# Start-up preparation spread over the engines and moved off the critical path, with the info/mask projection placed in two partition halves of PSUM

A Trainium2 kernel in raw Bass, reviewed for correctness before it was run.

## The reference

~~~python
import numpy as np
import jax
import jax.numpy as jnp
def _softmax(x, axis=-1):
    return jax.nn.softmax(x, axis=axis)
def _gelu(x):
    return jax.nn.gelu(x, approximate=True)
def _silu(x):
    return jax.nn.silu(x)
def _sigmoid(x):
    return jax.nn.sigmoid(x)
def _layernorm(x, axis=-1, eps=1e-05):
    m = jnp.mean(x, axis=axis, keepdims=True)
    v = jnp.var(x, axis=axis, keepdims=True)
    return (x - m) / jnp.sqrt(v + eps)
def _scatter_add(tgt, idx, src, axis=0):
    return tgt.at[idx].add(src)
def _segment_sum(src, seg, n):
    return jax.ops.segment_sum(src, seg, n)
kernel_name = 'mk_conv_attn_hybrid_d2_conv_nchw256_r4_91917a'
def setup_inputs(seed: int=0):
    np.random.seed(seed)
    _w = jnp.asarray
    def _rec_inputs():
        import jax
        import jax.numpy as jnp
        _gk = jax.random.key(seed)
        x = 7.22e-05 + 1 * jax.random.normal(jax.random.fold_in(_gk, 1), (32, 64, 32, 32), jnp.float32)
        return x
    x = _rec_inputs()
    def _L0_conv_setup():
        import jax, jax.numpy as jnp
        import numpy as np
        B, C, H, W = (32, 64, 32, 32)
        IC, MC, OC = (16, 16, 64)
        key = jax.random.key(seed)
        k = jax.random.split(key, 7)
        s = 1.0 / np.sqrt(C)
        s2 = 1.0 / np.sqrt(IC * MC)
        return {'x': jax.random.normal(k[0], (B, C, H, W), dtype=jnp.float32), 'info_w': jax.random.uniform(k[1], (IC, C), jnp.float32, -s, s), 'info_b': jax.random.uniform(k[2], (IC,), jnp.float32, -s, s), 'mask_w': jax.random.uniform(k[3], (MC, C), jnp.float32, -s, s), 'mask_b': jax.random.uniform(k[4], (MC,), jnp.float32, -s, s), 'out_w': jax.random.uniform(k[5], (OC, IC * MC), jnp.float32, -s2, s2), 'out_b': jax.random.uniform(k[6], (OC,), jnp.float32, -s2, s2)}
    _L0_conv_all = _L0_conv_setup()
    _L0_conv_in = {k: v for k, v in _L0_conv_all.items() if k in ('info_w', 'info_b', 'mask_w', 'mask_b', 'out_w', 'out_b')}
    del _L0_conv_all
    def _L1_attn_setup():
        import jax, jax.numpy as jnp
        import numpy as np
        NHEAD = 8
        ATT_EPS = 1e-06
        LN_EPS = 1e-05
        def _layernorm(x, g, b):
            mu = jnp.mean(x, axis=-1, keepdims=True)
            var = jnp.mean(jnp.square(x - mu), axis=-1, keepdims=True)
            return (x - mu) * jax.lax.rsqrt(var + LN_EPS) * g + b
        key = jax.random.key(seed)
        ks = jax.random.split(key, 7)
        N, L, C = (4, 4096, 64)
        s = 1.0 / np.sqrt(C)
        return {'x': jax.random.normal(ks[0], (N, L, C), jnp.float32), 'Wq': jax.random.normal(ks[1], (C, C), jnp.float32) * s, 'Wk': jax.random.normal(ks[2], (C, C), jnp.float32) * s, 'Wv': jax.random.normal(ks[3], (C, C), jnp.float32) * s, 'Wm': jax.random.normal(ks[4], (C, C), jnp.float32) * s, 'W1': jax.random.normal(ks[5], (2 * C, 2 * C), jnp.float32) * (1.0 / np.sqrt(2 * C)), 'W2': jax.random.normal(ks[6], (2 * C, C), jnp.float32) * (1.0 / np.sqrt(2 * C)), 'g1': jnp.ones((C,), jnp.float32), 'b1': jnp.zeros((C,), jnp.float32), 'g2': jnp.ones((C,), jnp.float32), 'b2': jnp.zeros((C,), jnp.float32)}
    _L1_attn_all = _L1_attn_setup()
    _L1_attn_in = {k: v for k, v in _L1_attn_all.items() if k in ('Wq', 'Wk', 'Wv', 'Wm', 'W1', 'W2', 'g1', 'b1', 'g2', 'b2')}
    del _L1_attn_all
    def _L1_ffn_setup():
        import jax, jax.numpy as jnp
        import numpy as np
        B, T, D, H, E = (16, 1024, 64, 128, 8)
        key = jax.random.key(seed)
        ks = jax.random.split(key, 5)
        x = jax.random.normal(ks[0], (B, T, D), dtype=jnp.float32)
        gate_w = jax.random.normal(ks[1], (D, E), dtype=jnp.float32) * 0.02
        gate_b = jnp.zeros((E,), dtype=jnp.float32)
        W1 = jax.random.normal(ks[2], (E, D, H), dtype=jnp.float32) * 0.02
        b1 = jnp.zeros((E, H), dtype=jnp.float32)
        W2 = jax.random.normal(ks[3], (E, H, D), dtype=jnp.float32) * 0.02
        b2 = jnp.zeros((E, D), dtype=jnp.float32)
        return {'x': x, 'gate_w': gate_w, 'gate_b': gate_b, 'W1': W1, 'b1': b1, 'W2': W2, 'b2': b2}
    _L1_ffn_all = _L1_ffn_setup()
    _L1_ffn_in = {k: v for k, v in _L1_ffn_all.items() if k in ('gate_w', 'gate_b', 'W1', 'b1', 'W2', 'b2')}
    del _L1_ffn_all
    return {'x': x, 'L0_conv_info_w': _L0_conv_in['info_w'], 'L0_conv_info_b': _L0_conv_in['info_b'], 'L0_conv_mask_w': _L0_conv_in['mask_w'], 'L0_conv_mask_b': _L0_conv_in['mask_b'], 'L0_conv_out_w': _L0_conv_in['out_w'], 'L0_conv_out_b': _L0_conv_in['out_b'], 'L1_attn_Wq': _L1_attn_in['Wq'], 'L1_attn_Wk': _L1_attn_in['Wk'], 'L1_attn_Wv': _L1_attn_in['Wv'], 'L1_attn_Wm': _L1_attn_in['Wm'], 'L1_attn_W1': _L1_attn_in['W1'], 'L1_attn_W2': _L1_attn_in['W2'], 'L1_attn_g1': _L1_attn_in['g1'], 'L1_attn_b1': _L1_attn_in['b1'], 'L1_attn_g2': _L1_attn_in['g2'], 'L1_attn_b2': _L1_attn_in['b2'], 'L1_ffn_gate_w': _L1_ffn_in['gate_w'], 'L1_ffn_gate_b': _L1_ffn_in['gate_b'], 'L1_ffn_W1': _L1_ffn_in['W1'], 'L1_ffn_b1': _L1_ffn_in['b1'], 'L1_ffn_W2': _L1_ffn_in['W2'], 'L1_ffn_b2': _L1_ffn_in['b2']}
def reference(x, L0_conv_info_w, L0_conv_info_b, L0_conv_mask_w, L0_conv_mask_b, L0_conv_out_w, L0_conv_out_b, L1_attn_Wq, L1_attn_Wk, L1_attn_Wv, L1_attn_Wm, L1_attn_W1, L1_attn_W2, L1_attn_g1, L1_attn_b1, L1_attn_g2, L1_attn_b2, L1_ffn_gate_w, L1_ffn_gate_b, L1_ffn_W1, L1_ffn_b1, L1_ffn_W2, L1_ffn_b2):
    import jax
    import jax.numpy as jnp
    def _L0_conv_ref(x, info_w, info_b, mask_w, mask_b, out_w, out_b):
        import jax, jax.numpy as jnp
        import numpy as np
        B, C, H, W = (32, 64, 32, 32)
        IC, MC, OC = (16, 16, 64)
        info = jax.nn.relu(jnp.einsum('ic,bchw->bihw', info_w, x) + info_b[None, :, None, None])
        mask = jax.nn.sigmoid(jnp.einsum('mc,bchw->bmhw', mask_w, x) + mask_b[None, :, None, None])
        expanded = (mask[:, :, None, :, :] * info[:, None, :, :, :]).reshape(x.shape[0], MC * IC, x.shape[2], x.shape[3])
        out = jax.nn.relu(jnp.einsum('oe,behw->bohw', out_w, expanded) + out_b[None, :, None, None])
        return out
    def _L1_attn_ref(x, Wq, Wk, Wv, Wm, W1, W2, g1, b1, g2, b2):
        import jax, jax.numpy as jnp
        import numpy as np
        NHEAD = 8
        ATT_EPS = 1e-06
        LN_EPS = 1e-05
        def _layernorm(x, g, b):
            mu = jnp.mean(x, axis=-1, keepdims=True)
            var = jnp.mean(jnp.square(x - mu), axis=-1, keepdims=True)
            return (x - mu) * jax.lax.rsqrt(var + LN_EPS) * g + b
        N, L, C = x.shape
        H = NHEAD
        D = C // H
        q = (x @ Wq).reshape(N, L, H, D)
        k = (x @ Wk).reshape(N, L, H, D)
        v = (x @ Wv).reshape(N, L, H, D)
        Q = jax.nn.elu(q) + 1.0
        K = jax.nn.elu(k) + 1.0
        v = v / L
        KV = jnp.einsum('nshd,nshv->nhdv', K, v)
        Z = 1.0 / (jnp.einsum('nlhd,nhd->nlh', Q, K.sum(axis=1)) + ATT_EPS)
        msg = jnp.einsum('nlhd,nhdv,nlh->nlhv', Q, KV, Z) * L
        msg = msg.reshape(N, L, C) @ Wm
        msg = _layernorm(msg, g1, b1)
        h = jnp.concatenate([x, msg], axis=-1) @ W1
        h = jax.nn.relu(h) @ W2
        msg = _layernorm(h, g2, b2)
        return x + msg
    def _L1_ffn_ref(x, gate_w, gate_b, W1, b1, W2, b2):
        import jax, jax.numpy as jnp
        import numpy as np
        B, T, D, H, E = (16, 1024, 64, 128, 8)
        Bb, Tt, Dd = x.shape
        Ee = gate_w.shape[1]
        xf = x.reshape(-1, Dd)
        N = xf.shape[0]
        logits = xf @ gate_w + gate_b
        probs = jax.nn.softmax(logits, axis=-1)
        top2_vals, top2_idx = jax.lax.top_k(probs, 2)
        cw = jnp.zeros((N, Ee), dtype=xf.dtype).at[jnp.arange(N)[:, None], top2_idx].add(top2_vals)
        def step(acc, params):
            w1, bb1, w2, bb2, we = params
            h = jax.nn.gelu(xf @ w1 + bb1, approximate=False)
            y = h @ w2 + bb2
            return (acc + we[:, None] * y, None)
        out, _ = jax.lax.scan(step, jnp.zeros_like(xf), (W1, b1, W2, b2, cw.T))
        return out.reshape(Bb, Tt, Dd)
    def _gn(v, G=32, eps=1e-05):
        B_, C_, H_, W_ = v.shape
        g = v.reshape(B_, G, C_ // G, H_, W_)
        m = jnp.mean(g, axis=(2, 3, 4), keepdims=True)
        s = jnp.var(g, axis=(2, 3, 4), keepdims=True)
        return ((g - m) / jnp.sqrt(s + eps)).reshape(v.shape)
    def _ln_c(v, eps=1e-06):
        m = jnp.mean(v, axis=1, keepdims=True)
        s = jnp.var(v, axis=1, keepdims=True)
        return (v - m) / jnp.sqrt(s + eps)
    def _ln_t(v, eps=1e-05):
        m = jnp.mean(v, axis=-1, keepdims=True)
        s = jnp.var(v, axis=-1, keepdims=True)
        return (v - m) / jnp.sqrt(s + eps)
    def _to_tokens(v):
        B_, C_, H_, W_ = v.shape
        return v.reshape(B_, C_, H_ * W_).transpose(0, 2, 1)
    def _from_tokens(t, like):
        B_, C_, H_, W_ = like.shape
        return t.transpose(0, 2, 1).reshape(B_, C_, H_, W_)
    x = x + _L0_conv_ref(_gn(x), L0_conv_info_w, L0_conv_info_b, L0_conv_mask_w, L0_conv_mask_b, L0_conv_out_w, L0_conv_out_b)
    t = _to_tokens(x)
    t = t + _L1_attn_ref(_ln_t(t), L1_attn_Wq, L1_attn_Wk, L1_attn_Wv, L1_attn_Wm, L1_attn_W1, L1_attn_W2, L1_attn_g1, L1_attn_b1, L1_attn_g2, L1_attn_b2)
    t = t + _L1_ffn_ref(_ln_t(t), L1_ffn_gate_w, L1_ffn_gate_b, L1_ffn_W1, L1_ffn_b1, L1_ffn_W2, L1_ffn_b2)
    x = _from_tokens(t, x)
    return x
_drawn_inputs = setup_inputs
def setup_inputs(seed=0):
    import zlib
    import numpy as np
    out = dict(_drawn_inputs(seed))
    spreads = {'L1_attn_g1': (1.0, 0.2),
     'L1_attn_b1': (0.0, 0.1),
     'L1_attn_g2': (1.0, 0.2),
     'L1_attn_b2': (0.0, 0.1),
     'L1_ffn_gate_b': (0.0, 0.8),
     'L1_ffn_b1': (0.0, 0.8),
     'L1_ffn_b2': (0.0, 0.8)}
    factors = {'L0_conv_mask_w': 2.686, 'L1_ffn_gate_w': 6.185, 'L1_ffn_W1': 8.0, 'L1_ffn_W2': 8.0}
    for name, (base, spread) in spreads.items():
        noise = np.random.default_rng([zlib.crc32(name.encode()), seed]).standard_normal(out[name].shape)
        drawn = base * np.exp(spread * noise) if base else spread * noise
        out[name] = jnp.asarray(drawn.astype(out[name].dtype))
    for name, factor in factors.items():
        out[name] = (out[name] * factor).astype(out[name].dtype)
    return out
~~~

## The kernel before

This version passed the check below.

Parts that the change does not touch are left out, as marked.

~~~python
from contextlib import ExitStack
import numpy as np
import concourse.bass as bass
from concourse import mybir
F32 = mybir.dt.float32
F32R = mybir.dt.float32r
I32 = mybir.dt.int32
ALU = mybir.AluOpType
ACT = mybir.ActivationFunctionType
AX_X = mybir.AxisListType.X
P = 128
C = 64
IMGS = 32
T = 1024
PAIRS = IMGS // 2
G = 2
GROUPS = PAIRS // G
CH = 512
NCH = T // CH
TB = T // P
IC = 16
E = 8
HD = 8
HID = 128
EP = E // 2
CH_UNITS = 2 * EP * 2
US = G * CH_UNITS
VW = P + 2
LN_EPS = 1e-5
ATT_EPS = 1e-6
LNS = 4
COLS = {}
# ... lines 33 to 40 left out
NW = _at
B_IM, B_OUT, G1, B1, G2, B2, B1E, B2E = 0, 1, 2, 3, 4, 5, 8, 16
NREP = 6
NSEL = 2 * EP
NORMS = 2 * TB
FAR = 1e30
HEADS = P // HD
RSQRT_GUESS = float(0x5F3759DF - 0x400000 - 0x80000000)
SCHEDULE = [
# ... lines 50 to 60 left out
CHAIN_STEPS = (1 + LNS) * 11
ROUTER_STEPS = 14
ROUTER = ("gates", "gate_exp", "choose_1", "choose_2", "gate_rows", "first_unit")
assert sum(n for _, n in SCHEDULE) == US
TAIL = sum(n for _, n in SCHEDULE[:[name for name, _ in SCHEDULE].index("first_unit")])
def build(nc, x, wpack, w1e, reps, out):
    xd = x.rearrange("(n two) c t -> n (two c) t", two=2)
    od = out.rearrange("(n two) c t -> n (two c) t", two=2)
    with ExitStack() as ctx:
        def sb(name, shape, dt=F32):
            return ctx.enter_context(nc.sbuf_tensor(name, shape, dt))
        def sem(name):
            return ctx.enter_context(nc.semaphore(name))
        def sems(name):
            return [sem(f"{name}{g}") for g in range(G)]
        W = sb("W", [P, NW])
        X = sb("X", [P, G, T])
        XB = sb("XB", [P, 2, G, T])
        XN = sb("XN", [P, G, T])
        T1 = sb("T1", [P, G, T])
        T2 = sb("T2", [P, G, T])
        BIG = sb("BIG", [P, G, 4, T])
        IM = sb("IM", [P, G, T], F32R)
        S = sb("S", [P, 2, G, 2, T], F32R)
        CT = sb("CT", [P, 2, G, T], F32R)
        RT = sb("RT", [P, G, 5 * P + NORMS])
        CHL = sb("CHL", [P, G, 2, P])
        KVM = sb("KVM", [P, G, P])
        KS = sb("KS", [P, G, HEADS])
        RZ = sb("RZ", [P, G, TB, HEADS])
        SM = sb("SM", [P, 4, G, NORMS])
        H = sb("H", [P, 2, 2, CH])
        ACC = sb("ACC", [P, G, 2, T])
        TM = sb("TM", [P, 2, CH])
        CW = sb("CW", [P, 2, CH])
        WMC = sb("WMC", [P, P])
        W2C = sb("W2C", [P, C])
        W1G = sb("W1G", [P, HID])
        BH = sb("BH", [P, 1])
        BT = sb("BT", [P, 1])
        WEH = sb("WEH", [P, E, HID], F32R)
        WEL = sb("WEL", [P, E, HID], F32R)
        REP = sb("REP", [P, NREP + NSEL, P], F32R)
        ST = sb("ST", [P, G, 32])
        def psum(name, columns):
            return ctx.enter_context(nc.psum_tensor(name, [P, columns], F32))
        R = [psum(f"R{s}", T) for s in range(G)]
        HP = [psum(f"HP{e}", CH) for e in range(2)]
        YC = [psum(f"YC{k}", CH) for k in range(2)]
        def w(name, rows=slice(0, P)):
            a, n = COLS[name]
            return W[rows, a:a + n]
        def col(k, rows=slice(0, P)):
            a = COLS["cols"][0] + k
            return W[rows, a:a + 1]
        XR = XN[:, :, :].bitcast(F32R)
        def half(c):
            return slice(c * CH, (c + 1) * CH)
        def token_blocks(c):
            return slice(c * TB // NCH, (c + 1) * TB // NCH)
        def img(k):
            return slice(k * C, (k + 1) * C)
        Q = [BIG[:, s, 0, :] for s in range(G)]
        K = [BIG[:, s, 1, :] for s in range(G)]
        V = [BIG[:, s, 2:4, :].rearrange("p a t -> p (a t)")[:, 0:TB * VW].rearrange("p (j c) -> p j c", c=VW)
             for s in range(G)]
        U = [[BIG[:, s, k, :] for k in range(2)] for s in range(G)]
        HA = [[BIG[:, s, 2 + k, :] for k in range(2)] for s in range(G)]
        w_in = sem("w_in")
        ct_zero = sem("ct_zero")
        prep_split = sem("prep_split")
        prep_pe = sem("prep_pe")
        prep_done = sem("prep_done")
        x_in = sems("x_in")
        gn_part = sem("gn_part")
        gn_stat = sem("gn_stat")
        gn_dev = sem("gn_dev")
        gn_avg = sem("gn_avg")
        gn_var = sem("gn_var")
        gn_done = sem("gn_done")
        im_ps = sem("im_ps")
        im_act = sem("im_act")
        hl_high = sem("hl_high")
# ... lines 144 to 206 left out
        PIECES = [(s, c) for s in range(G) for c in range(NCH)]
        def nth(n, s, c=None):
            if c is None:
                return (n - 1) * G + s + 1
            return ((n - 1) * G + s) * NCH + c + 1
        LAST = NCH - 1
        def unit(u):
            return u // CH_UNITS, u // (2 * EP) % 2, u // 2 % EP, u % 2
        ADDS = US // EP * (EP - 1)
# ... lines 216 to 221 left out
        def turn(a, b, c, par, parts):
# ... lines 223 to 226 left out
            if b is not None:
                ends, started = parts(None, b, par)
                stages["finish_0"] = ends.get("finish_0")
                router, _ = parts(b, None, 1 - par)
                stages.update((name, router.get(name)) for name in ROUTER)
            if a is not None:
                dense, _ = parts(a, None, par)
                stages.update((name, f) for name, f in dense.items()
                              if name not in ROUTER and not name.startswith("finish"))
            u = US - TAIL
            for name, units in SCHEDULE:
# ... lines 238 to 246 left out
        def turns(eng, parts, apart=0):
            turn(0, None, None, 0, parts)
            turn(1, 0, None, 1, parts)
            with eng.Fori(0, GROUPS // 2 - 1 - apart) as i:
                turn(i * 2 + 2, i * 2 + 1, i * 2, 0, parts)
                turn(i * 2 + 3, i * 2 + 2, i * 2 + 1, 1, parts)
            for a in range(GROUPS - 2 * apart, GROUPS):
                turn(a, a - 1, a - 2, a % 2, parts)
            turn(None, GROUPS - 1, GROUPS - 2, 0, parts)
            turn(None, None, GROUPS - 1, 1, parts)
        def exists(g):
            return not isinstance(g, int) or 0 <= g < GROUPS
        block = ctx.enter_context(nc.Block())
        @block.sync
        def _(sp):
            sp.dma_start(W[:, :], wpack).then_inc(w_in, 16)
            sp.dma_start(BIG[:, 0, 0, :], w1e).then_inc(w_in, 16)
            sp.dma_start(BIG[:, 0, 1:3, :].rearrange("p a t -> p (a t)")[:, 0:(NREP + NSEL) * P],
                         reps).then_inc(w_in, 16)
            for s in range(G):
                sp.dma_start(X[:, s, :], xd[s]).then_inc(x_in[s], 16)
            def parts(a, b, par):
                def message_norm():
                    for s in range(G):
                        sp.wait_ge(msg_norm, nth(a + 1, s, LAST))
                        for k in range(2):
                            sp.dma_start(U[s][k][0:C, :], XN[img(k), s, :]).then_inc(u_in[s], 16)
                            sp.dma_start(U[s][k][C:P, :], T2[img(k), s, :]).then_inc(u_in[s], 16)
                def next_input():
                    if isinstance(a, int) and a == GROUPS - 1:
                        return
                    for s in range(G):
                        sp.wait_ge(xs_done, nth(a + 1, s))
                        sp.dma_start(X[:, s, :], xd[a * G + G + s]).then_inc(x_in[s], 16)
                def expert_input():
                    for s in range(G):
                        sp.wait_ge(sp_low, nth(a + 1, s, LAST))
                        for k in range(2):
                            sp.dma_start(S[0:C, par, s, k, :].bitcast(F32), XN[img(k), s, :])\
                                .then_inc(s_in[s], 16)
                            sp.dma_start(S[C:P, par, s, k, :].bitcast(F32), T2[img(k), s, :])\
                                .then_inc(s_in[s], 16)
                def gate_weights():
                    sp.wait_ge(cwt_done, a + 1)
                    for s in range(G):
                        for part in range(2):
                            sp.dma_start(CT[16 * part:16 * part + 16, par, s, :].bitcast(F32),
                                         CHL[:, s, part, :]).then_inc(ct_in[s], 16)
                def store(s):
                    sp.wait_ge(fin_done, (b * G + s + 1) * NCH)
                    sp.dma_start(od[b * G + s], XB[:, 1 - par, s, :]).then_inc(out_done[s], 16)
                return {"features_1": next_input, "features_2": message_norm,
                                  "features_4": expert_input, "gate_rows": gate_weights, "finish_0": lambda: store(0),
                                  "finish_1": lambda: store(1)}, lambda u: None
            turns(sp, parts, apart=1)
            for s in range(G):
                sp.wait_ge(out_done[s], GROUPS * 16)
        @block.tensor
        def _(pe):
            mm = nc.tensor.matmul
            pe.wait_ge(w_in, 48)
            mm(R[0][:, 0:P], w("wm_t"), w("center"), start=True, stop=True)
            mm(R[0][:, CH:CH + C], w("w2_t"), w("center")[:, 0:C], start=True, stop=True)
            mm(R[1][:, 0:1], w("w1"), col(B1), start=True, stop=True).then_inc(prep_pe, 1)
            pe.wait_ge(prep_done, 1)
            def parts(a, b, par):
                def group_stats():
                    for s in range(G):
                        pe.wait_ge(gn_stat, nth(a + 1, s))
                        if exists(a - 1):
                            pe.wait_ge(lg_done, nth(a, s))
                        mm(R[s][:, 0:2], w("pairavg"), ST[:, s, 12:14], start=True, stop=True).then_inc(gn_avg, 1)
                def info_mask():
                    for s, c in PIECES:
                        pe.wait_ge(gn_done, nth(a + 1, s))
                        mm(R[s][0:C, half(c)], w("wim"), XN[:, s, half(c)], start=True, stop=True).then_inc(im_ps, 1)
                def replicate(n):
                    for s, c in PIECES:
                        if n == 0:
                            pe.wait_ge(hl_done, nth(a + 1, s, c))
                            if exists(a - 1):
                                pe.wait_ge(cwt_done, a)
                        elif n % 3 == 1:
                            pe.wait_ge(ir_done, nth(a * 2 + n // 3 + 1, s, c))
                        else:
                            pe.wait_ge(prod_done, nth(a * 4 + (n + 1) // 3 + n // 3, s, c))
                        mm(R[s][:, half(c)], REP[:, n, :], IM[:, s, half(c)], start=True, stop=True).then_inc(rep_ps, 1)
                def conv_out():
                    for s, c in PIECES:
                        pe.wait_ge(prod_done, nth(a * 4 + 4, s, c))
                        for h in range(2):
                            for k in range(2):
                                last = mm(R[s][img(k), half(c)], w("ow")[:, C * h:C * h + C],
                                          BIG[:, s, 2 * k + h, half(c)], start=(h == 0), stop=(h == 1))
                        last.then_inc(oc_ps, 1)
                def blocks(c):
                    return range(c * TB // NCH, (c + 1) * TB // NCH)
                def tokens(s, c, src):
                    for j in blocks(c):
                        last = nc.tensor.transpose(R[s][:, P * j:P * j + P], src[:, s, P * j:P * j + P], w("ident"))
                    return last
                def centre_1():
                    for s, c in PIECES:
                        pe.wait_ge(x1_done, nth(a + 1, s, c))
                        if exists(a - 2):
                            pe.wait_ge(fin_done, nth(a - 1, 1, LAST))
                        by_token(s, c, X, w("center")).then_inc(ln_ps, 1)
                def features(k):
                    for s, c in PIECES:
                        pe.wait_ge(ln_tok, nth(a * LNS + k, s, c))
                        tokens(s, c, T1).then_inc(ln_back, 1)
                def query():
                    for s, c in PIECES:
                        pe.wait_ge(xb_part, nth(a + 1, s, c))
                        mm(R[s][:, half(c)], w("wq"), XN[:, s, half(c)], start=True, stop=True).then_inc(qk_ps, 1)
                def by_token(s, c, src, weights):
                    for j in blocks(c):
# ... lines 364 to 366 left out
                def key():
                    for s, c in PIECES:
                        pe.wait_ge(qk_done, nth(a * 2 + 1, s, c))
                        by_token(s, c, XN, w("wk")).then_inc(qk_ps, 1)
                def value():
                    for s, c in PIECES:
                        pe.wait_ge(qk_done, nth(a * 2 + 2, s, c))
                        by_token(s, c, XN, w("wv")).then_inc(v_ps, 1)
                def key_value():
                    for s in range(G):
# ... lines 377 to 401 left out
                def message():
                    for s, c in PIECES:
                        pe.wait_ge(att_done, nth(a + 1, s, c))
                        by_token(s, c, T1, WMC[:, :]).then_inc(ln_ps, 1)
                def hidden(k):
                    for s, c in PIECES:
# ... lines 408 to 420 left out
                def tokens_3():
                    for s, c in PIECES:
                        pe.wait_ge(y2_done, nth(a + 1, s, c))
                        tokens(s, c, T1).then_inc(ln_ps, 1)
                def centre_4():
                    for s, c in PIECES:
                        pe.wait_ge(x2_done, nth(a + 1, s, c))
                        if exists(a - 1):
                            pe.wait_ge(fin_done, nth(a, 0, LAST))
                        by_token(s, c, XB[:, par, :, :], w("center")).then_inc(ln_ps, 1)
                def gates():
                    for s, c in PIECES:
# ... lines 433 to 454 left out
                def gate_weights(u):
# ... lines 456 to 460 left out
                    mm(YC[u % 2][:, :], REP[:, NREP + k * EP + ep, :], CT[:, 1 - par, s, half(c)],
                       start=True, stop=True).then_inc(cwb_ps, 1)
                def expert(u):
                    s, k, ep, c = unit(u)
# ... lines 465 to 476 left out
                def finish(s):
                    pe.wait_ge(comb_done, b * US + (s + 1) * CH_UNITS)
                    pe.wait_ge(acc_done, b * ADDS + adds((s + 1) * CH_UNITS))
                    if exists(b + 1 + s):
                        pe.wait_ge(oc_act if s else x2_done, nth(b + 2 + s, 0, LAST))
                    for c in range(NCH):
                        for k in range(2):
                            last = mm(R[0][img(k), half(c)], w("fold"), ACC[:, s, k, half(c)], start=True, stop=True)
                        last.then_inc(fin_ps, 1)
                return {
                    "group_stats": group_stats, "info_mask": info_mask,
                    "info_0": lambda: replicate(0), "low_0": lambda: replicate(1),
# ... lines 489 to 494 left out
                    "message": message, "features_2": lambda: features(2),
                    "hidden_0": lambda: hidden(0), "hidden_1": lambda: hidden(1),
                    "hidden_out": hidden_out, "tokens_3": tokens_3,
                    "features_3": lambda: features(3), "centre_4": centre_4,
                    "features_4": lambda: features(4), "gates": gates, "gate_rows": gate_rows,
                    "first_unit": lambda: hidden_layers(a, par, 0),
                    "finish_0": lambda: finish(0), "finish_1": lambda: finish(1),
                }, expert
            turns(pe, parts)
        @block.scalar
        def _(act):
            f = nc.scalar.activation
            act.wait_ge(w_in, 48)
            f(BT[:, :], col(B_IM), ACT.Copy, scale=0.5).then_inc(prep_split, 1)
            act.wait_ge(prep_done, 1)
            act.wait_ge(prep_split, 1)
            def parts(a, b, par):
                def info_mask():
                    for s, c in PIECES:
                        act.wait_ge(im_ps, nth(a + 1, s, c))
                        f(T1[0:32, s, half(c)], R[s][0:32, half(c)], ACT.Relu, bias=col(B_IM, slice(0, 32)))
                        f(T1[32:64, s, half(c)], R[s][32:64, half(c)], ACT.Tanh, bias=BT[32:64, :], scale=0.5)\
                            .then_inc(im_act, 1)
                def info(k):
                    for s, c in PIECES:
                        act.wait_ge(rep_ps, nth(a * NREP + 3 * k + 1, s, c))
                        f(T2[:, s, half(c)], R[s][:, half(c)], ACT.Copy).then_inc(ir_done, 1)
                def conv_out():
                    for s, c in PIECES:
                        act.wait_ge(oc_ps, nth(a + 1, s, c))
                        f(T1[:, s, half(c)], R[s][:, half(c)], ACT.Relu, bias=col(B_OUT), scale=0.5).then_inc(oc_act, 1)
                def square(k):
                    for s, c in PIECES:
                        act.wait_ge(ln_ps, nth(a * LNS + k, s, c))
                        f(T2[:, s, half(c)], R[s][:, half(c)], ACT.Square).then_inc(ln_sq, 1)
                def features_1():
                    for s, c in PIECES:
                        act.wait_ge(ln_back, nth(a * LNS + 1, s, c))
                        f(XN[:, s, half(c)], R[s][:, half(c)], ACT.Copy)
                        if c == 0 and exists(a - 2):
                            act.wait_ge(out_done[s], a * 16 - 16)
                        f(XB[:, par, s, half(c)], R[s][:, half(c)], ACT.Identity, bias=col(B2)).then_inc(xb_part, 1)
                def features_4():
                    copy_out(ln_back, a * LNS + 4, T1, xf_done)
                    for s, c in PIECES:
                        act.wait_ge(xf_done, nth(a + 1, s, c))
                        f(XR[:, s, half(c)], T1[:, s, half(c)], ACT.Copy).then_inc(sp_high, 1)
                def copy_out(ready, n, dst, done):
                    for s, c in PIECES:
                        act.wait_ge(ready, nth(n, s, c))
                        f(dst[:, s, half(c)], R[s][:, half(c)], ACT.Copy).then_inc(done, 1)
                def exponential(n):
                    for s, c in PIECES:
                        act.wait_ge(qk_ps, nth(a * 2 + n, s, c))
                        f(T1[:, s, half(c)], R[s][:, half(c)], ACT.Exp).then_inc(qk_exp, 1)
                def value():
                    for s, c in PIECES:
                        act.wait_ge(v_ps, nth(a + 1, s, c))
                        f(V[s][:, token_blocks(c), 0:P], R[s][:, half(c)].rearrange("p (j c) -> p j c", c=P),
                          ACT.Copy).then_inc(v_done, 1)
                def hidden(k):
                    for s, c in PIECES:
                        act.wait_ge(h_ps, nth(a * 2 + k + 1, s, c))
                        f(HA[s][k][:, half(c)], R[s][:, half(c)], ACT.Relu, bias=BH[:, :]).then_inc(h_done, 1)
                def exponential_of_gates():
                    act.wait_ge(lg_shifted, a + 1)
                    f(gt(1), gt(0), ACT.Exp).then_inc(gate_exp, 1)
                def gelu(g, u):
                    ep = unit(u)[2]
                    for e in range(2):
                        act.wait_ge(l1_ps, (g * US + u) * 2 + e + 1)
                        f(H[:, u % 2, e, :], HP[e][:, :], ACT.Gelu, bias=col(B1E + 2 * ep + e))\
                            .then_inc(gelu_done, 1)
                def gate_weights(u):
                    if u >= 2 or not (isinstance(b, int) and b == 0):
                        act.wait_ge(comb_done, b * US + u - 1)
                    act.wait_ge(cwb_ps, b * US + u + 1)
                    f(CW[:, u % 2, :], YC[u % 2][:, :], ACT.Copy).then_inc(cwb_done, 1)
                def expert(u):
                    if u == 0:
                        gate_weights(0)
                    if u + 1 < US:
                        gelu(b, u + 1)
                        gate_weights(u + 1)
                return {
                    "info_mask": info_mask, "info_0": lambda: info(0), "info_1": lambda: info(1),
                    "conv_out": conv_out, "centre_1": lambda: square(1), "features_1": features_1,
                    "query": lambda: exponential(1), "key": lambda: exponential(2), "value": value,
                    "attended": lambda: copy_out(att_ps, a + 1, T1, att_done),
                    "message": lambda: square(2),
                    "features_2": lambda: copy_out(ln_back, a * LNS + 2, T2, msg_norm),
                    "hidden_0": lambda: hidden(0), "hidden_1": lambda: hidden(1),
                    "hidden_out": lambda: copy_out(y2_ps, a + 1, T1, y2_done),
                    "tokens_3": lambda: square(3), "centre_4": lambda: square(4),
                    "features_4": features_4,
                    "gate_exp": exponential_of_gates, "first_unit": lambda: gelu(a, 0),
                }, expert
            turns(act, parts)
        @block.gpsimd
        def _(pool):
            nc.gpsimd.memset(CT[:, :, :, :].bitcast(F32), 0.0).then_inc(ct_zero, 1)
            def parts(a, b, par):
                def residual():
                    for s in range(G):
                        pool.wait_ge(xb_part, nth(a + 1, s, LAST))
                        nc.gpsimd.tensor_tensor(XB[:, par, s, :], XB[:, par, s, :], X[:, s, :], ALU.add)\
                            .then_inc(xs_done, 1)
                def expert(u):
                    s, k, ep, c = unit(u)
                    if ep:
                        pool.wait_ge(comb_done, b * US + u + 1)
                        acc = ACC[:, s, k, half(c)]
                        nc.gpsimd.tensor_tensor(acc, TM[:, u % 2, :], acc, ALU.add).then_inc(acc_done, 1)
                return {"features_1": residual}, expert
            turns(pool, parts)
        @block.vector
        def _(dve):
            v = nc.vector
            dve.wait_ge(w_in, 48)
            raw = BIG[:, 0, 0, :].rearrange("p (e h) -> p e h", h=HID)
            v.tensor_copy(WEH[:, :, :], raw).then_inc(dve_prep, 1)
            v.tensor_copy(REP[:, :, :], BIG[:, 0, 1:3, :].rearrange("p a t -> p (a t)")
                          [:, 0:(NREP + NSEL) * P].rearrange("p (n c) -> p n c", c=P)).then_inc(dve_prep, 1)
            dve.wait_ge(dve_prep, 1)
            v.tensor_tensor(WEL[:, :, :], raw, WEH[:, :, :].bitcast(F32), ALU.subtract).then_inc(dve_prep, 1)
            v.tensor_scalar(W1G[:, :], w("w1"), col(G1), None, ALU.mult).then_inc(dve_prep, 1)
            dve.wait_ge(prep_pe, 1)
            v.tensor_copy(WMC[:, :], R[0][:, 0:P]).then_inc(dve_prep, 1)
            v.tensor_copy(W2C[:, :], R[0][:, CH:CH + C]).then_inc(dve_prep, 1)
            v.tensor_copy(BH[:, :], R[1][:, 0:1]).then_inc(dve_prep, 1)
            dve.wait_ge(dve_prep, 7)
            dve.wait_ge(ct_zero, 1)
            v.memset(ST[:, 0, 30:31], 0.0).then_inc(prep_done, 1)
            def parts(a, b, par):
                steps = {chain: 0, router: 0}
                def link(ins, signal=chain, per_group=CHAIN_STEPS):
                    steps[signal] += 1
                    ins.then_inc(signal, 1)
                    dve.wait_ge(signal, a * per_group + steps[signal])
                def rlink(ins):
                    link(ins, router, ROUTER_STEPS)
                def rsqrt(n):
                    hz, t, y = (SM[:, k, :, 0:n] for k in (1, 2, 3))
                    link(v.tensor_scalar(y.bitcast(I32), hz.bitcast(I32), -0.5, RSQRT_GUESS, ALU.mult, ALU.add))
                    for _ in range(3):
                        link(v.tensor_tensor(t, y, y, ALU.mult))
                        link(v.tensor_tensor(t, t, hz, ALU.mult))
                        link(v.scalar_tensor_tensor(out=y, in0=t, scalar=-1.5, in1=y, op0=ALU.add, op1=ALU.mult))
                def channel_stats():
                    for s in range(G):
                        dve.wait_ge(x_in[s], a * 16 + 16)
                        for c in range(NCH):
                            ins = v.bn_stats(ST[:, s, 6 * c:6 * c + 6], X[:, s, half(c)])
                        ins.then_inc(gn_part, 1)
                    for s in range(G):
                        dve.wait_ge(gn_part, nth(a + 1, s))
                        v.memset(ST[:, s, 31:32], 0.0)
                        v.bn_aggr(ST[:, s, 12:14], ST[:, s, 0:12]).then_inc(gn_stat, 1)
                def group_stats():
                    for s in range(G):
                        dve.wait_ge(gn_avg, nth(a + 1, s))
                        dve.wait_ge(gn_stat, nth(a + 1, s))
                        v.tensor_tensor(ST[:, s, 14:15], ST[:, s, 12:13], R[s][:, 0:1], ALU.subtract)\
                            .then_inc(gn_dev, 1)
                    for s in range(G):
                        dve.wait_ge(gn_dev, nth(a + 1, s))
                        v.scalar_tensor_tensor(out=SM[:, 0, s, 0:1], in0=ST[:, s, 14:15], scalar=ST[:, s, 14:15],
                                               in1=R[s][:, 1:2], op0=ALU.mult, op1=ALU.add).then_inc(gn_var, 1)
                    dve.wait_ge(gn_var, nth(a + 1, G - 1))
                    link(v.tensor_scalar(SM[:, 1, :, 0:1], SM[:, 0, :, 0:1], LN_EPS, 0.5, ALU.add, ALU.mult))
                    rsqrt(1)
                def group_norm():
                    for s in range(G):
                        if exists(a - 1):
                            dve.wait_ge(s_in[s], a * 64)
                        v.tensor_scalar(XN[:, s, :], X[:, s, :], R[s][:, 0:1], SM[:, 3, s, 0:1],
                                        ALU.subtract, ALU.mult).then_inc(gn_done, 1)
                def info_mask():
                    for s, c in PIECES:
                        dve.wait_ge(im_act, nth(a + 1, s, c))
                        high = IM[0:C, s, half(c)]
                        v.tensor_copy(high, T1[0:C, s, half(c)]).then_inc(hl_high, 1)
                        dve.wait_ge(hl_high, nth(a + 1, s, c))
                        v.tensor_tensor(IM[C:P, s, half(c)], T1[0:C, s, half(c)], high.bitcast(F32),
                                        ALU.subtract).then_inc(hl_done, 1)
                def product(k, h):
                    for s, c in PIECES:
                        if h == 0:
                            dve.wait_ge(ir_done, nth(a * 2 + k + 1, s, c))
                        dve.wait_ge(rep_ps, nth(a * NREP + 3 * k + h + 2, s, c))
                        v.scalar_tensor_tensor(out=BIG[:, s, 2 * k + h, half(c)], in0=R[s][:, half(c)], scalar=1.0,
                                               in1=T2[:, s, half(c)], op0=ALU.add, op1=ALU.mult)\
# ... lines 687 to 702 left out
                def rstd(k):
# ... lines 704 to 706 left out
                    rsqrt(NORMS)
                def scale(s):
                    for c in range(NCH):
                        v.tensor_tensor(norms(T1[:, s, half(c)]), norms(R[s][:, half(c)]),
                                        SM[:, 3, s, some_norms(c)].unsqueeze(2)
                                        .broadcast_to([P, NORMS // NCH, C]), ALU.mult).then_inc(ln_tok, 1)
                def elu_plus_one(n, dst):
                    for s, c in PIECES:
                        dve.wait_ge(qk_exp, nth(a * 2 + n, s, c))
                        v.tensor_scalar(T1[:, s, half(c)], T1[:, s, half(c)], 1.0, None, ALU.min).then_inc(qk_min, 1)
                    for s, c in PIECES:
                        dve.wait_ge(qk_min, nth(a * 2 + n, s, c))
# ... lines 719 to 727 left out
                def denominator():
                    for s in range(G):
                        dve.wait_ge(den_ps, nth(a + 1, s))
                        v.tensor_scalar(RZ[:, s, :, :], R[s][:, 0:TB * HEADS].rearrange("p (j h) -> p j h", h=HEADS),
                                        ATT_EPS, None, ALU.add).then_inc(den_eps, 1)
                    for s in range(G):
                        dve.wait_ge(den_eps, nth(a + 1, s))
                        v.reciprocal(RZ[:, s, :, :], RZ[:, s, :, :]).then_inc(den_done, 1)
                def numerator():
                    for s, c in PIECES:
# ... lines 738 to 740 left out
                        v.tensor_tensor(T2[:, s, half(c)].rearrange("p (h d) -> p h d", d=HD),
                                        R[s][:, half(c)].rearrange("p (h d) -> p h d", d=HD),
                                        RZ[:, s, token_blocks(c), :].rearrange("p j h -> p (j h)").unsqueeze(2)
                                        .broadcast_to([P, TB * HEADS // NCH, HD]), ALU.mult).then_inc(msg_done, 1)
                def features_3():
                    for s, c in PIECES:
# ... lines 747 to 805 left out
                def expert(u):
# ... lines 807 to 812 left out
                    v.scalar_tensor_tensor(out=dst, in0=YC[u % 2][:, :], scalar=col(B2E + ep), in1=CW[:, u % 2, :],
                                           op0=ALU.add, op1=ALU.mult).then_inc(comb_done, 1)
                def finish(s):
                    for c in range(NCH):
# ... lines 817 to 837 left out
def kernel(**inputs):
# ... lines 839 to 841 left out
    wp = np.zeros((P, NW), np.float32)
    def put(name, a, rows=0, at=0):
        a = np.atleast_2d(a)
        c = COLS[name][0] + at
        wp[rows:rows + a.shape[0], c:c + a.shape[1]] = a
    info, mask, ow = f("L0_conv_info_w"), f("L0_conv_mask_w"), f("L0_conv_out_w")
    wm, w1, w2 = f("L1_attn_Wm"), f("L1_attn_W1"), f("L1_attn_W2")
    centre = np.eye(C, dtype=np.float32) - np.float32(1 / C)
    for k in range(2):
        r = k * C
        put("wim", info.T, r, IC * k)
        put("wim", mask.T, r, 2 * IC + IC * k)
        put("center", centre, r, r)
        put("mean", np.full((C, C), 1 / C, np.float32), r, r)
        put("wq", f("L1_attn_Wq"), r, r)
        put("wk", f("L1_attn_Wk"), r, r)
        put("wv", f("L1_attn_Wv"), r, r)
        put("wm_t", wm.T, r, r)
        put("gw", f("L1_ffn_gate_w"), r, E * k)
        put("fold", np.eye(C, dtype=np.float32), r)
        put("cols", f("L0_conv_info_b")[:, None], IC * k, B_IM)
        put("cols", f("L0_conv_mask_b")[:, None], 2 * IC + IC * k, B_IM)
        put("cols", f("L0_conv_out_b")[:, None], r, B_OUT)
        put("cols", f("L1_attn_g2")[:, None], r, G2)
        put("cols", f("L1_attn_b2")[:, None], r, B2)
    for h in range(2):
        put("ow", ow.T[P * h:P * h + P], 0, C * h)
    put("w1", w1)
    put("w2_t", w2.T)
    put("headmask", np.kron(np.eye(P // HD), np.ones((HD, HD))).astype(np.float32))
    put("pairavg", np.kron(np.eye(C), np.full((2, 2), 0.5)).astype(np.float32))
    put("ident", np.eye(P, dtype=np.float32))
    put("cols", np.ones((C, 1), np.float32), 0, G1)
    put("cols", f("L1_attn_g1")[:, None], C, G1)
    put("cols", f("L1_attn_b1")[:, None], C, B1)
    put("gb", np.broadcast_to(np.tile(f("L1_ffn_gate_b"), 2 * TB), (P, 2 * TB * E)))
    put("rank", np.broadcast_to(np.tile(np.arange(E, 0, -1, dtype=np.float32), 2 * TB), (P, 2 * TB * E)))
    we1, we2 = f("L1_ffn_W1"), f("L1_ffn_W2")
    for e in range(E):
        put("w2e", we2[e], 0, C * e)
        put("cols", f("L1_ffn_b1")[e][:, None], 0, B1E + e)
        put("cols", f("L1_ffn_b2")[e][:, None], C * (e % 2), B2E + e // 2)
    w1e = np.concatenate([we1.transpose(1, 0, 2).reshape(C, E * HID)] * 2, axis=0)
    reps = np.zeros((P, NREP + NSEL, P), np.float32)
    for k in range(2):
        for part in range(2):
            for o in range(P):
                reps[C * part + IC * k + o % IC, 3 * k, o] = 1
                for h in range(2):
                    reps[C * part + 2 * IC + IC * k + o // IC + HD * h, 3 * k + 1 + h, o] = 1
                for ep in range(EP):
                    reps[16 * part + E * k + 2 * ep + o // C, NREP + EP * k + ep, o] = 1
# ... lines 894 to 897 left out
    aps = [nc.dram_tensor(n, a.shape, F32, kind="ExternalInput").ap() for n, a in arrays.items()]
    out = nc.dram_tensor("out", (IMGS, C, T), F32, kind="ExternalOutput").ap()
# ... lines 900 to 903 left out
~~~

## The change

The kernel used to hold TensorE, ScalarE and VectorE until all constants were loaded and prepared. The new version loads the first inputs before the weights, gives the replication and expert weights their own semaphore, and splits the preparation: ScalarE rounds REP and WEH, GpSimd forms WEL, and VectorE folds the attention weights after its first channel statistics. TensorE does its preparatory products in a YC bank so that R is free for group 0, and it waits for the prepared weights only before the first replication. The info/mask projection of the second token half now lands on partitions 64 to 127, with the biases duplicated there.

~~~diff
--- before.py
+++ after.py
@@ -112,8 +112,10 @@
             return W[rows, a:a + n]
         def col(k, rows=slice(0, P)):
             a = COLS["cols"][0] + k
             return W[rows, a:a + 1]
+        raw_w1e = BIG[:, 0, 0, :]
+        raw_reps = BIG[:, 0, 1:3, :].rearrange("p a t -> p (a t)")[:, 0:(NREP + NSEL) * P]
         XR = XN[:, :, :].bitcast(F32R)
         def half(c):
             return slice(c * CH, (c + 1) * CH)
         def token_blocks(c):
@@ -126,10 +128,11 @@
              for s in range(G)]
         U = [[BIG[:, s, k, :] for k in range(2)] for s in range(G)]
         HA = [[BIG[:, s, 2 + k, :] for k in range(2)] for s in range(G)]
         w_in = sem("w_in")
+        r_in = sem("r_in")
         ct_zero = sem("ct_zero")
-        prep_split = sem("prep_split")
+        act_prep = sem("act_prep")
         prep_pe = sem("prep_pe")
         prep_done = sem("prep_done")
         x_in = sems("x_in")
         gn_part = sem("gn_part")
@@ -255,17 +258,18 @@
             turn(None, GROUPS - 1, GROUPS - 2, 0, parts)
             turn(None, None, GROUPS - 1, 1, parts)
         def exists(g):
             return not isinstance(g, int) or 0 <= g < GROUPS
+        def starting(a):
+            return isinstance(a, int) and a == 0
         block = ctx.enter_context(nc.Block())
         @block.sync
         def _(sp):
-            sp.dma_start(W[:, :], wpack).then_inc(w_in, 16)
-            sp.dma_start(BIG[:, 0, 0, :], w1e).then_inc(w_in, 16)
-            sp.dma_start(BIG[:, 0, 1:3, :].rearrange("p a t -> p (a t)")[:, 0:(NREP + NSEL) * P],
-                         reps).then_inc(w_in, 16)
             for s in range(G):
                 sp.dma_start(X[:, s, :], xd[s]).then_inc(x_in[s], 16)
+            sp.dma_start(W[:, :], wpack).then_inc(w_in, 16)
+            sp.dma_start(raw_reps, reps).then_inc(r_in, 16)
+            sp.dma_start(raw_w1e, w1e).then_inc(r_in, 16)
             def parts(a, b, par):
                 def message_norm():
                     for s in range(G):
                         sp.wait_ge(msg_norm, nth(a + 1, s, LAST))
@@ -303,25 +307,28 @@
                 sp.wait_ge(out_done[s], GROUPS * 16)
         @block.tensor
         def _(pe):
             mm = nc.tensor.matmul
-            pe.wait_ge(w_in, 48)
-            mm(R[0][:, 0:P], w("wm_t"), w("center"), start=True, stop=True)
-            mm(R[0][:, CH:CH + C], w("w2_t"), w("center")[:, 0:C], start=True, stop=True)
-            mm(R[1][:, 0:1], w("w1"), col(B1), start=True, stop=True).then_inc(prep_pe, 1)
-            pe.wait_ge(prep_done, 1)
+            pe.wait_ge(w_in, 16)
+            mm(YC[0][:, 0:P], w("wm_t"), w("center"), start=True, stop=True)
+            mm(YC[0][:, P:P + C], w("w2_t"), w("center")[:, 0:C], start=True, stop=True)
+            mm(YC[0][:, P + C:P + C + 1], w("w1"), col(B1), start=True, stop=True).then_inc(prep_pe, 1)
             def parts(a, b, par):
                 def group_stats():
                     for s in range(G):
                         pe.wait_ge(gn_stat, nth(a + 1, s))
                         if exists(a - 1):
                             pe.wait_ge(lg_done, nth(a, s))
                         mm(R[s][:, 0:2], w("pairavg"), ST[:, s, 12:14], start=True, stop=True).then_inc(gn_avg, 1)
                 def info_mask():
-                    for s, c in PIECES:
+                    for s in range(G):
                         pe.wait_ge(gn_done, nth(a + 1, s))
-                        mm(R[s][0:C, half(c)], w("wim"), XN[:, s, half(c)], start=True, stop=True).then_inc(im_ps, 1)
+                        for c in range(NCH):
+                            mm(R[s][img(c), half(c)], w("wim"), XN[:, s, half(c)], start=True, stop=True)\
+                                .then_inc(im_ps, 1)
                 def replicate(n):
+                    if n == 0 and starting(a):
+                        pe.wait_ge(prep_done, 2)
                     for s, c in PIECES:
                         if n == 0:
                             pe.wait_ge(hl_done, nth(a + 1, s, c))
                             if exists(a - 1):
@@ -503,18 +510,21 @@
             turns(pe, parts)
         @block.scalar
         def _(act):
             f = nc.scalar.activation
-            act.wait_ge(w_in, 48)
-            f(BT[:, :], col(B_IM), ACT.Copy, scale=0.5).then_inc(prep_split, 1)
-            act.wait_ge(prep_done, 1)
-            act.wait_ge(prep_split, 1)
+            act.wait_ge(w_in, 16)
+            f(BT[:, :], col(B_IM), ACT.Copy, scale=0.5).then_inc(act_prep, 1)
+            act.wait_ge(r_in, 32)
+            f(REP[:, :, :], raw_reps.rearrange("p (n c) -> p n c", c=P), ACT.Copy).then_inc(act_prep, 1)
+            f(WEH[:, :, :], raw_w1e.rearrange("p (e h) -> p e h", h=HID), ACT.Copy).then_inc(act_prep, 1)
+            act.wait_ge(act_prep, 1)
             def parts(a, b, par):
                 def info_mask():
                     for s, c in PIECES:
                         act.wait_ge(im_ps, nth(a + 1, s, c))
-                        f(T1[0:32, s, half(c)], R[s][0:32, half(c)], ACT.Relu, bias=col(B_IM, slice(0, 32)))
-                        f(T1[32:64, s, half(c)], R[s][32:64, half(c)], ACT.Tanh, bias=BT[32:64, :], scale=0.5)\
+                        info, mask = slice(C * c, C * c + 32), slice(C * c + 32, C * c + 64)
+                        f(T1[0:32, s, half(c)], R[s][info, half(c)], ACT.Relu, bias=col(B_IM, info))
+                        f(T1[32:64, s, half(c)], R[s][mask, half(c)], ACT.Tanh, bias=BT[mask, :], scale=0.5)\
                             .then_inc(im_act, 1)
                 def info(k):
                     for s, c in PIECES:
                         act.wait_ge(rep_ps, nth(a * NREP + 3 * k + 1, s, c))
@@ -592,8 +602,11 @@
             turns(act, parts)
         @block.gpsimd
         def _(pool):
             nc.gpsimd.memset(CT[:, :, :, :].bitcast(F32), 0.0).then_inc(ct_zero, 1)
+            pool.wait_ge(act_prep, 3)
+            nc.gpsimd.tensor_tensor(WEL[:, :, :], raw_w1e.rearrange("p (e h) -> p e h", h=HID),
+                                    WEH[:, :, :].bitcast(F32), ALU.subtract).then_inc(prep_done, 1)
             def parts(a, b, par):
                 def residual():
                     for s in range(G):
                         pool.wait_ge(xb_part, nth(a + 1, s, LAST))
@@ -609,23 +622,18 @@
             turns(pool, parts)
         @block.vector
         def _(dve):
             v = nc.vector
-            dve.wait_ge(w_in, 48)
-            raw = BIG[:, 0, 0, :].rearrange("p (e h) -> p e h", h=HID)
-            v.tensor_copy(WEH[:, :, :], raw).then_inc(dve_prep, 1)
-            v.tensor_copy(REP[:, :, :], BIG[:, 0, 1:3, :].rearrange("p a t -> p (a t)")
-                          [:, 0:(NREP + NSEL) * P].rearrange("p (n c) -> p n c", c=P)).then_inc(dve_prep, 1)
-            dve.wait_ge(dve_prep, 1)
-            v.tensor_tensor(WEL[:, :, :], raw, WEH[:, :, :].bitcast(F32), ALU.subtract).then_inc(dve_prep, 1)
-            v.tensor_scalar(W1G[:, :], w("w1"), col(G1), None, ALU.mult).then_inc(dve_prep, 1)
-            dve.wait_ge(prep_pe, 1)
-            v.tensor_copy(WMC[:, :], R[0][:, 0:P]).then_inc(dve_prep, 1)
-            v.tensor_copy(W2C[:, :], R[0][:, CH:CH + C]).then_inc(dve_prep, 1)
-            v.tensor_copy(BH[:, :], R[1][:, 0:1]).then_inc(dve_prep, 1)
-            dve.wait_ge(dve_prep, 7)
-            dve.wait_ge(ct_zero, 1)
-            v.memset(ST[:, 0, 30:31], 0.0).then_inc(prep_done, 1)
+            def prepare():
+                dve.wait_ge(w_in, 16)
+                v.tensor_scalar(W1G[:, :], w("w1"), col(G1), None, ALU.mult).then_inc(dve_prep, 1)
+                dve.wait_ge(prep_pe, 1)
+                v.tensor_copy(WMC[:, :], YC[0][:, 0:P]).then_inc(dve_prep, 1)
+                v.tensor_copy(W2C[:, :], YC[0][:, P:P + C]).then_inc(dve_prep, 1)
+                v.tensor_copy(BH[:, :], YC[0][:, P + C:P + C + 1]).then_inc(dve_prep, 1)
+                dve.wait_ge(dve_prep, 4)
+                dve.wait_ge(ct_zero, 1)
+                v.memset(ST[:, 0, 30:31], 0.0).then_inc(prep_done, 1)
             def parts(a, b, par):
                 steps = {chain: 0, router: 0}
                 def link(ins, signal=chain, per_group=CHAIN_STEPS):
                     steps[signal] += 1
@@ -649,8 +657,10 @@
                     for s in range(G):
                         dve.wait_ge(gn_part, nth(a + 1, s))
                         v.memset(ST[:, s, 31:32], 0.0)
                         v.bn_aggr(ST[:, s, 12:14], ST[:, s, 0:12]).then_inc(gn_stat, 1)
+                    if starting(a):
+                        prepare()
                 def group_stats():
                     for s in range(G):
                         dve.wait_ge(gn_avg, nth(a + 1, s))
                         dve.wait_ge(gn_stat, nth(a + 1, s))
@@ -858,10 +868,11 @@
         put("wv", f("L1_attn_Wv"), r, r)
         put("wm_t", wm.T, r, r)
         put("gw", f("L1_ffn_gate_w"), r, E * k)
         put("fold", np.eye(C, dtype=np.float32), r)
-        put("cols", f("L0_conv_info_b")[:, None], IC * k, B_IM)
-        put("cols", f("L0_conv_mask_b")[:, None], 2 * IC + IC * k, B_IM)
+        for c in range(NCH):
+            put("cols", f("L0_conv_info_b")[:, None], C * c + IC * k, B_IM)
+            put("cols", f("L0_conv_mask_b")[:, None], C * c + 2 * IC + IC * k, B_IM)
         put("cols", f("L0_conv_out_b")[:, None], r, B_OUT)
         put("cols", f("L1_attn_g2")[:, None], r, G2)
         put("cols", f("L1_attn_b2")[:, None], r, B2)
     for h in range(2):
~~~

## The check

The check is the build for the chip, then a run in the instruction-level simulator with its race detector on. The run must end, and the outputs must be finite and agree with the reference within bounds. The ways it can end:

A. it passes
B. a data race: two accesses to the same memory (SBUF, PSUM or DRAM) that nothing orders, a PSUM bank conflict among them
C. a semaphore race: a wait that different increments can meet, or an increment or clear that is not ordered with a wait and can change what the wait sees
D. deadlock or hang: instructions wait on each other for ever, whether the build finds the cycle, the simulator stops, or the run times out
E. NaN or inf turns up in an output or on the way
F. wrong values: finite, but they differ from the reference by more than the check allows
G. a read of memory that was never written or still holds another tile's data, or an access out of bounds
H. the build refuses the kernel: no space, an operand or instruction that the hardware rules do not allow, or a check of the builder such as low-precision accumulation
I. the chip stops the program with an error

## The review, before the run

**Raw weights in BIG.**
- SP loads `raw_reps` and `raw_w1e` under `r_in`, 16 each. ScalarE waits `r_in, 32`, which needs both.
- ScalarE's three increments of `act_prep` are BT, REP and WEH. GpSimd waits 3, so its reads of `raw_w1e` and WEH follow the load and the rounding.
- The first overwrite of BIG is `product(0, 0)`. It waits `rep_ps` from replication 1, which TensorE issues after `pe.wait_ge(prep_done, 2)`. That wait covers GpSimd's read and, through `act_prep`, both ScalarE reads.

**`prep_done`.** It gets one increment from GpSimd (WEL) and one from the VectorE memset. The only remaining wait is for 2, so both are required and their order is irrelevant. `starting(a)` is true only for the integer 0. Both the replication and `channel_stats` are dense stages, so each addition runs once, in the first turn. The router call `parts(0, None, 0)` picks neither.

**Counts.**
- `w_in` has one DMA, and three waits for 16.
- `dve_prep` is W1G, WMC, W2C and BH, with a wait for 4.
- `act.wait_ge(act_prep, 1)` is met by the in-order first increment, BT. The old VectorE code used the same pattern.

**YC[0].** Three `start=True` products share one bank, at columns 0–127, 128–191 and 192. Each later start clears the written bits but not the data; the Trainium skill's PSUM page says unwritten bytes stay readable. None of the three accumulates onto another. VectorE reads after `prep_pe`, which the last product raises. The next writer of YC[0] is the expert code, after TensorE has passed `prep_done, 2`.

**Dropped ScalarE wait.** ScalarE no longer waits for `prep_done`, yet it reads BH in `hidden`. That read follows `h_ps`, raised by TensorE after its `prep_done` wait, so it is ordered. BT has its own wait. W is covered by `w_in` on TensorE, ScalarE and VectorE. VectorE's `channel_stats` runs before its `w_in` wait but touches only X and ST.

**CT.** The zeroing is ordered by `ct_zero` into VectorE. VectorE then orders TensorE through `prep_done`, and the DMAs through `cwt_done`.

**Deadlock.** GpSimd needs ScalarE, and ScalarE needs only DMAs. `prepare` needs DMAs, TensorE's first products and the CT memset. TensorE's group statistics need only `gn_stat`, which is raised before `prepare`. There is no cycle.

**Info/mask layout.**
- Piece c goes to `R[s][img(c), half(c)]`. The `wim` output is 64 rows, so c=1 fills 64–127 of the second bank. `conv_out` already writes such a slice.
- ScalarE reads 64–95 and 96–127 and writes T1 0–31 and 32–63. Biases sit at `C * c + IC * k` and `C * c + 2 * IC + IC * k`, so rows 64–127 of `B_IM` and of BT hold the right values. Bias and input partitions agree.
- VectorE already moves rows 0–63 to 64–127 for IM, so a quadrant shift is not new to the kernel.
- Replication overwrites each half only after `hl_done` for that piece.

**Earlier users of R.** `group_stats` waits `lg_done`. `cwt_done` is waited for in replication 0, not in `info_mask`, and the body of `gate_rows` is not shown. CHL uses all 128 partitions per image pair, so a transposed gate block should span 0–127. Such a block would have met the old writes at 0–63. The order that protected the old version should therefore still hold.

**Numerics.** The ScalarE copy to F32R is already used for XR. The GpSimd subtract makes the same low part as before; any difference in rounding falls on an already small residue.

**Least trust.** The GpSimd `tensor_tensor` writing an F32R output is the weakest place, since the visible code has no earlier case and even bitcasts the CT memset. Next is the new use of R partitions 64–127 against the router stage that is not shown.

A 86%, B 4%, C 2%, D 1%, E 1%, F 1%, G 1%, H 4%, I 0%.

Forecast: A.

## The result

The version passed the check.

## Which parts matter

Each of these was run through the same check:

- the change without its part at lines 307 to 324 (from `pe.wait_ge(w_in, 48)`) of the kernel before: deadlocked ("DeadlockException: Deadlock detected! / simulate(): machine quiescent with 44 timeline(s) still parked — deadlock: /   core 0 I-353: parked on DeviceAcquire { device: Engine { engine: PE, component: WAIT_STAGE }, role: OTHER, parts: DeviceParts { mask: 65535, mode: 0 } }")

## Why

**The TensorE part and the semaphore split belong together.** SP now raises `w_in` through one DMA, `sp.dma_start(W[:, :], wpack).then_inc(w_in, 16)`. The other two loads raise `r_in`. The highest value `w_in` can reach is therefore 16, and all three waits on it were lowered to 16.

The run with the part at lines 307 to 324 left out shows the cost of missing one. TensorE's first instruction is then still `pe.wait_ge(w_in, 48)`. The only increment, from SP's `W` load, gives 16, so the wait is never met.

By the code, VectorE then stops further on, in `prepare`, at `dve.wait_ge(prep_pe, 1)`. That increment sits behind TensorE's stuck wait. The tool reports a deadlock with a timeline parked on the PE wait stage. It does not name the semaphore, so `w_in` follows from the counts.

**The late gate covers every preparation.** TensorE waits `prep_done, 2` before replication 0 of group 0. One increment is GpSimd's WEL subtract, which waited `act_prep, 3` and so follows BT, REP and WEH. The other is VectorE's memset after `dve_prep, 4` and `ct_zero, 1`.

REP, WEH, WEL, W1G, WMC, W2C, BH and the CT zeroing are all behind the gate. A wait for 1 could be met by either engine and would leave the other's tiles uncovered (not run).

**BIG is reused only after the raw weights are read.** `raw_w1e` and `raw_reps` occupy BIG of slot 0. The first writer there is `product(0, 0)`, which waits for `rep_ps` of replication 1. TensorE issues that after the gate. If ScalarE's wait on `r_in` were 16, either load, or part of both, could still be in flight (not run).

**ScalarE may run ahead.** It lost its `prep_done` wait but still reads BH in `hidden`. That read waits `h_ps`, which TensorE raises after the gate.

**YC[0] replaces R for the preparation.** The three products use columns 0–127, 128–191 and 192. Each starts its own group and none accumulates. The Trainium skill's PSUM page says a first matmul clears the written-bits of its zone and leaves the data, so the earlier products survive.

VectorE reads after `prep_pe`. The expert code writes YC only after the gate, which follows those copies. Moving out of R lets group 0's statistics use R while VectorE is still folding weights. With the products left in `R[0]`, `group_stats` would write the same bank with no preparation wait before it (not run).

**The new info/mask placement is matched at both ends.** TensorE writes `R[s][img(c), half(c)]`. ScalarE reads rows `C * c` to `C * c + 63` and uses biases from those same partitions. The host code repeats both biases at `C * c`. `wp` starts as zeros, so without that repetition the second half would have had zero biases and finite wrong values (not run).

**Once-only code runs once.** `starting(a)` needs the integer 0, and both stages that use it are dense stages, so loop trips and later turns skip it.

**Not settled.** Only one part was left out in a run, so the other orderings rest on the clean full run and on reading. The earlier users of R partitions 64 to 127 sit partly in lines left out above; the clean race check is the evidence there. Nothing shows how close the values are to their bounds.

## On a chip

The pass does not show that ScalarE's copies into REP and WEH and GpSimd's subtract into WEL round to F32R on a chip as the simulator models them, nor that start-up gets shorter; nothing shown covers either. The Trainium skill's PSUM page says two engines on one bank and quadrant at once raise an error on the chip; for YC[0] the code keeps them apart through `prep_pe` and `prep_done`.

## The review in hindsight

The forecast was right. The deciding step was to count each semaphore afresh: "`w_in` has one DMA, and three waits for 16", and for `prep_done`, "The only remaining wait is for 2, so both are required and their order is irrelevant." The run with the TensorE part left out confirms that the first count matters: an old wait for 48 against 16 stops the machine.

The second good step was to follow the wait ScalarE had lost to its one dependent read, BH in `hidden`, and to find `h_ps` in its place.

The place named as least trustworthy, GpSimd writing an F32R tile, turned out to build and to keep the values within bounds. The argument on the earlier users of R leaned on a guess about the shape of the gate block ("should span 0–127"). It was marked as such, and the clean run stands in for the proof.

## What to carry to other kernels

When one load semaphore is split into several, recount every wait on the old one: a wait left at 48 against a total of 16 deadlocked here. When a start-up barrier is moved later, list every tile it used to cover, find the first reader of each, and the first later writer of any scratch the preparation reads, and the chain that now orders each of them. If several engines raise the new gate, check that the wait asks for the sum of all their increments.
